# A change to a kernel

A Trainium2 kernel in raw Bass. Each change is traced through the code before it is run; then its result is given, and at the end why.

## The kernel

This version passes the check below.

~~~python
from contextlib import ExitStack
import numpy as np
import concourse.bass as bass
from concourse import mybir
F32 = mybir.dt.float32
I32 = mybir.dt.int32
BF16 = mybir.dt.bfloat16
F16 = mybir.dt.float16
ALU = mybir.AluOpType
ACT = mybir.ActivationFunctionType
P = 128
FIELDS = 40
E = 32
PER = P // E
GROUPS = FIELDS // PER
NB = 512
TILES = NB // P
HOT_GROUPS = 3
GATHERED = list(range(HOT_GROUPS, GROUPS))
EARLY_TURNS = list(range(HOT_GROUPS, PER))
TABLE_PARTS = 3
HOT_SLOTS = 3
BURSTS = [(g, c) for c in range(GROUPS) for g in range(c + 1)]
BURST_UNITS = [1 if g == c else 2 for g, c in BURSTS]
BURST_START = [sum(BURST_UNITS[:n]) for n in range(len(BURSTS))]
UNITS = sum(BURST_UNITS)
T_SLOTS = 3
PROD_SLOTS = 6
BATCHES = UNITS // 2
Z_SLOTS = E // PER
Z_BANKS = -(-BATCHES // Z_SLOTS)
Z_RING = 12
E_RING = 14
ROW_SLOTS = 10
H1_TILES = 4
H2_TILES = 2
DENSE_AT = PER * (BATCHES - (Z_BANKS - 1) * Z_SLOTS)
DIAGONAL = [[(0, 1), (1, 2), (0, 3)], [(2, 0), (3, 1), (2, 3)]]
W_PIECES = [(0, 4), (4, 6), (6, 8), (8, 10)]
assert UNITS % 2 == 0
def block_of(g, c):
    return c * (c + 1) // 2 + g
def first_unit(k, b):
    return k * UNITS + BURST_START[b]
def last_unit_with(k, c):
    b = block_of(c, GROUPS - 1)
    return first_unit(k, b) + BURST_UNITS[b] - 1
def item(k, c):
    return k * GROUPS + c
def hot_pieces(k, h, blocks):
    return [("hot", k, h, n) for n in range(blocks[h])]
def layer1_pieces(k, m):
    return [("layer1", k, m, kb) for kb in range(Z_BANKS)]
def layer2_pieces(k, m):
    return [("layer2", k, m, j) for j in range(H1_TILES)]
def layer3_pieces(k):
    return [("layer3", k, j) for j in range(H2_TILES)]
def between(k, chunks, blocks):
    at = {}
    if k == 0:
        turns = {c: block_of(0, c) - 2 for c in range(HOT_GROUPS + 1, GROUPS)}
        for c, b in turns.items():
            at.setdefault(b, []).append(("turn", 0, c))
        for h, c in zip(range(HOT_GROUPS), range(GROUPS - 1 - HOT_GROUPS, GROUPS - 1)):
            begin, room = turns[c] + 1, turns[c + 1] - turns[c] - 1
            for n, piece in enumerate(hot_pieces(1, h, blocks)):
                at.setdefault(begin + n * room // blocks[h], []).append(piece)
        at.setdefault(len(BURSTS) - 4, []).extend(("turn", 1, c) for c in EARLY_TURNS)
        return at
    plan = [(layer1_pieces(k - 1, 0), 0, 6), ([("turn", k, 4), ("turn", k, 5)], 7, 7),
            (layer1_pieces(k - 1, 1), 7, 12), (layer1_pieces(k - 1, 2), 13, 18), ([("turn", k, 6)], 18, 18),
            (layer1_pieces(k - 1, 3), 19, 24), ([("turn", k, 7)], 25, 25), ("hot", 0, 25, 29),
            (layer2_pieces(k - 1, 0), 30, 32), ([("turn", k, 8)], 33, 33), (layer2_pieces(k - 1, 1), 33, 35),
            ("hot", 1, 36, 42), ([("turn", k, 9)], 42, 42), (layer3_pieces(k - 1), 43, 44), ("hot", 2, 45, 52),
            ([("turn", k + 1, c) for c in EARLY_TURNS], 53, 53)]
    for entry in plan:
        pieces, first, last = entry[0], *entry[-2:]
        if pieces == "hot":
            pieces = hot_pieces(k + 1, entry[1], blocks) if entry[1] < HOT_GROUPS else []
        if pieces and pieces[0][1] < chunks:
            for n, piece in enumerate(pieces):
                at.setdefault(first + n * (last + 1 - first) // len(pieces), []).append(piece)
    return at
LAST_BLOCK = {}
def steps_of(chunks, blocks):
    for h in range(HOT_GROUPS):
        LAST_BLOCK[h] = blocks[h] - 1
    steps = []
    for h in range(HOT_GROUPS):
        steps += hot_pieces(0, h, blocks)
    steps.append(("turn", 0, HOT_GROUPS))
    reduced = 0
    for k in range(chunks):
        pieces = between(k, chunks, blocks)
        for b in range(len(BURSTS)):
            steps.append(("gen", k, b))
            steps += pieces.get(b, [])
            while 2 * reduced + 1 < first_unit(k, b):
                steps.append(("red", reduced))
                reduced += 1
    while reduced < chunks * BATCHES:
        steps.append(("red", reduced))
        reduced += 1
    k = chunks - 1
    steps += [("layer1", k, m, kb) for kb in range(Z_BANKS) for m in range(H1_TILES)]
    steps += layer2_pieces(k, 0) + layer2_pieces(k, 1) + layer3_pieces(k)
    hots = [n for n, s in enumerate(steps) if s[0] == "hot"]
    out = [("one_hot", *steps[n][1:]) for n in hots[:HOT_SLOTS - 1]]
    ahead = {n: ("one_hot", *steps[later][1:]) for n, later in zip(hots, hots[HOT_SLOTS - 1:])}
    for n, step in enumerate(steps):
        out.append(step)
        if n in ahead:
            out.append(ahead[n])
    return out
def use_of(step):
    kind, k = step[:2]
    if kind == "turn":
        return ("e", k, step[2]), True, True
    if kind == "hot":
        return ("e", k, step[2]), step[3] == 0, step[3] == LAST_BLOCK[step[2]]
    if kind == "layer1":
        return ("h1", k, step[2]), step[3] == 0, step[3] == Z_BANKS - 1
    if kind == "layer2":
        return ("h2", k, step[2]), step[3] == 0, step[3] == H1_TILES - 1
    if kind == "layer3":
        return ("y", k, 0), step[2] == 0, step[2] == H2_TILES - 1
    return None, False, False
def tower_kernel(nc, idx_lay, tables, w_lay, w1_lay, b1, w2, b2, w3, dense_t, ident_in, select_in, hot_ids,
                 hot_tables, row_numbers, field_blocks, out):
    batch = dense_t.shape[1]
    chunks = batch // NB
    H1, H2 = w2.shape
    M1, M2 = H1 // P, H2 // P
    GATHER = 16 * PER * TILES
    blocks = [max(field_blocks[h]) for h in range(HOT_GROUPS)]
    block_at = [sum(blocks[:h]) for h in range(HOT_GROUPS)]
    all_blocks = sum(blocks)
    assert M1 == H1_TILES and M2 == H2_TILES
    steps = steps_of(chunks, blocks)
    uses = []
    for step in steps:
        use, _, ends = use_of(step)
        if ends:
            uses.append(use)
    use_no = {use: n for n, use in enumerate(uses)}
    one_hots = [step[1:] for step in steps if step[0] == "one_hot"]
    one_hot_no = {s: n for n, s in enumerate(one_hots)}
    looked_up_to = {s: sum(o[2] < blocks[o[1]] - 1 for o in one_hots[:n + 1]) for n, s in enumerate(one_hots)}
    in_tail = {("h1", chunks - 1, m): m for m in range(M1)} | {("h2", chunks - 1, m): M1 + m for m in range(M2)}
    items = [(k, c) for k in range(chunks) for c in GATHERED]
    item_no = {kc: n for n, kc in enumerate(items)}
    hot_ids_16 = nc.dram_tensor("hot_ids_16", [chunks, HOT_GROUPS * PER * NB], F16, kind="Internal").ap()
    out_v = out.rearrange("(k b) o -> k o b", b=NB)
    dense_v = dense_t.rearrange("d (k b) -> k d b", b=NB)
    dense_rows = dense_t.shape[0]
    with ExitStack() as ctx:
        def sb(name, shape, dt=F32):
            return ctx.enter_context(nc.sbuf_tensor(name, shape, dt))
        def ps(name, shape):
            return ctx.enter_context(nc.psum_tensor(name, shape, F32))
        def sem(name):
            return ctx.enter_context(nc.semaphore(name))
        w_sb = sb("w_sb", [P, len(BURSTS), P])
        e_t = sb("e_t", [P, E_RING, NB])
        rows = sb("rows", [P, ROW_SLOTS, TILES, P])
        prod = sb("prod", [P, PROD_SLOTS, 2, NB])
        z_sb = sb("z_sb", [P, Z_RING, NB])
        w1_sb = sb("w1_sb", [P, Z_BANKS, H1])
        w2_sb = sb("w2_sb", [P, M1, H2])
        w3_sb = sb("w3_sb", [P, M2])
        b1_sb = sb("b1_sb", [P, M1])
        b2_sb = sb("b2_sb", [P, M2])
        h1_sb = sb("h1_sb", [P, M1, NB])
        h2_sb = sb("h2_sb", [P, M2, NB])
        y_sb = sb("y_sb", [1, NB])
        idx = sb("idx", [P, batch // P, FIELDS], I32)
        ident = sb("ident", [P, P])
        select = sb("select", [P, 2 * E - PER])
        tables_16 = sb("tables_16", [P, all_blocks, TABLE_PARTS, PER, E], BF16)
        row_number = sb("row_number", [P, max(blocks)])
        hot_sb = sb("hot_sb", [P, HOT_GROUPS * PER, NB], F16)
        one_hot = sb("one_hot", [P, HOT_SLOTS, PER, NB], BF16)
        hot_cols = HOT_GROUPS * PER * batch // P
        ids_raw = sb("ids_raw", [P, hot_cols], I32)
        ids_half = sb("ids_half", [P, hot_cols], F16)
        z_flat = z_sb[:, :, :].rearrange("p s b -> p (s b)")
        table_cols = PER * E
        assert 2 * max(blocks) * table_cols + sum(blocks) * table_cols <= Z_RING * NB
        tables_raw = z_flat[:, 0:all_blocks * table_cols].rearrange("p (v f) -> p v f", f=table_cols)
        rest_at = all_blocks * table_cols
        tables_rest = z_flat[:, rest_at:rest_at + max(blocks) * table_cols].rearrange("p (v f) -> p v f", f=table_cols)
        table_parts = tables_16[:, :, :, :, :].rearrange("p v s f e -> p s v (f e)")
        t_ps = ps("t_ps", [P, 2 * T_SLOTS, NB])
        z_ps = ps("z_ps", [P, NB])
        x_ps = ps("x_ps", [P, NB])
        idx_loaded = sem("idx_loaded")
        selects_loaded = sem("selects_loaded")
        w_loaded = [sem(f"w_loaded{n}") for n in range(len(W_PIECES))]
        consts = sem("consts")
        hot_ids_raw = sem("hot_ids_raw")
        tables_loaded = [sem(f"tables_loaded{h}") for h in range(HOT_GROUPS)]
        numbers_loaded = sem("numbers_loaded")
        table_copied = sem("table_copied")
        table_split = sem("table_split")
        ids_halved = sem("ids_halved")
        ids_kept = sem("ids_kept")
        hot_ids_loaded = sem("hot_ids_loaded")
        one_hot_made = sem("one_hot_made")
        looked_up = sem("looked_up")
        gathered = [sem(f"gathered{s}") for s in range(ROW_SLOTS)]
        x_made = sem("x_made")
        x_taken = sem("x_taken")
        gen_done = sem("gen_done")
        mult_done = sem("mult_done")
        red_done = sem("red_done")
        z_read = sem("z_read")
        dense_loaded = sem("dense_loaded")
        stored = sem("stored")
        CONSTS = 16 * 5
        block = ctx.enter_context(nc.Block())
        def bank_of(use):
            return t_ps[:, in_tail[use], :] if use in in_tail else x_ps[:, :]
        def e_slot(k, c):
            return item(k, c) % E_RING
        @block.sync
        def _(sp):
            sp.dma_start(idx[:, :, :], idx_lay).then_inc(idx_loaded, 16)
            for n, (first, last) in enumerate(W_PIECES):
                a, b = block_of(0, first), block_of(0, last)
                sp.dma_start(w_sb[:, a:b, :], w_lay[:, a:b, :]).then_inc(w_loaded[n], 16)
                if n == 0:
                    sp.wait_ge(ids_halved, 1)
                    sp.dma_start(hot_ids_16.rearrange("k n -> (k n)").rearrange("(p n) -> p n", p=P),
                                 ids_half[:, :]).then_inc(ids_kept, 16)
                    sp.wait_ge(ids_kept, 16)
                    sp.dma_start(hot_sb[:, :, :], hot_ids_16[0].unsqueeze(0).broadcast_to(
                        [P, HOT_GROUPS * PER * NB]).rearrange("p (f b) -> p f b", b=NB)).then_inc(hot_ids_loaded, 16)
            sp.dma_start(w1_sb[:, :, :], w1_lay).then_inc(consts, 16)
            sp.dma_start(b1_sb[:, :], b1).then_inc(consts, 16)
            sp.dma_start(b2_sb[:, :], b2).then_inc(consts, 16)
            sp.dma_start(w3_sb[:, :], w3).then_inc(consts, 16)
            sp.dma_start(w2_sb[:, :, :], w2.rearrange("(m p) n -> p m n", p=P)).then_inc(consts, 16)
            for step in steps:
                kind, k = step[:2]
                if kind == "one_hot" and step[2:] == (HOT_GROUPS - 1, blocks[-1] - 1) and k + 1 < chunks:
                    sp.wait_ge(one_hot_made, one_hot_no[step[1:]] + 1)
                    sp.dma_start(hot_sb[:, :, :], hot_ids_16[k + 1].unsqueeze(0).broadcast_to(
                        [P, HOT_GROUPS * PER * NB]).rearrange("p (f b) -> p f b", b=NB)).then_inc(hot_ids_loaded, 16)
                elif kind == "red" and step[1] % BATCHES == BATCHES - 1:
                    chunk = step[1] // BATCHES
                    bank = chunk * Z_BANKS + Z_BANKS - 1
                    sp.wait_ge(z_read, bank + 1)
                    sp.dma_start(z_sb[DENSE_AT:DENSE_AT + dense_rows, bank % Z_RING, :],
                                 dense_v[chunk]).then_inc(dense_loaded, 16)
                elif kind == "layer3" and step[2] == M2 - 1:
                    sp.wait_ge(x_taken, use_no["y", k, 0] + 1)
                    sp.dma_start(out_v[k], y_sb[:, :]).then_inc(stored, 16)
            sp.wait_ge(stored, chunks * 16)
        @block.gpsimd
        def _(pool):
            pool.wait_ge(idx_loaded, 16)
            for n, (k, c) in enumerate(items):
                slot = n % ROW_SLOTS
                if n >= ROW_SLOTS:
                    pool.wait_ge(x_made, use_no["e", *items[n - ROW_SLOTS]] + 1)
                for t in range(TILES):
                    for f in range(PER):
                        pool.indirect_dma_start(
                            out=rows[:, slot, t, E * f:E * f + E], out_offset=None,
                            in_=tables[PER * c + f],
                            in_offset=bass.IndirectOffsetOnAxis(
                                ap=idx[:, k * TILES + t, PER * c + f:PER * c + f + 1], axis=0),
                        ).then_inc(gathered[slot], 16)
        @block.scalar
        def _(act):
            act.dma_start(ids_raw[:, :], hot_ids).then_inc(hot_ids_raw, 16)
            for h in range(HOT_GROUPS):
                at = slice(block_at[h], block_at[h] + blocks[h])
                act.dma_start(tables_raw[:, at, :], hot_tables[:, at, :]).then_inc(tables_loaded[h], 16)
                if h == 0:
                    act.dma_start(row_number[:, :], row_numbers).then_inc(numbers_loaded, 16)
                    act.dma_start(ident[:, :], ident_in).then_inc(selects_loaded, 16)
                    act.dma_start(select[:, :], select_in).then_inc(selects_loaded, 16)
            act.wait_ge(hot_ids_raw, 16)
            nc.scalar.copy(ids_half[:, :], ids_raw[:, :]).then_inc(ids_halved, 1)
            for h in range(HOT_GROUPS):
                at = slice(block_at[h], block_at[h] + blocks[h])
                act.wait_ge(tables_loaded[h], 16)
                nc.scalar.copy(table_parts[:, 0, at], tables_raw[:, at, :]).then_inc(table_copied, 1)
                act.wait_ge(table_split, 2 * h + 1)
                nc.scalar.copy(table_parts[:, 1, at], tables_rest[:, 0:blocks[h], :]).then_inc(table_copied, 1)
            for step in steps:
                kind, k = step[:2]
                use, _, ends = use_of(step)
                if ends:
                    act.wait_ge(x_made, use_no[use] + 1)
                if kind in ("turn", "hot") and ends:
                    c = step[2]
                    if item(k, c) >= E_RING:
                        before = divmod(item(k, c) - E_RING, GROUPS)
                        act.wait_ge(mult_done, last_unit_with(*before) + 1)
                    nc.scalar.copy(e_t[:, e_slot(k, c), :], x_ps[:, :]).then_inc(x_taken, 1)
                elif kind == "layer1" and ends:
                    m = step[2]
                    if k == 0 and m == 0:
                        act.wait_ge(consts, CONSTS)
                    nc.scalar.activation(h1_sb[:, m, :], bank_of(use), ACT.Relu,
                                         bias=b1_sb[:, m:m + 1]).then_inc(x_taken, 1)
                elif kind == "layer2" and ends:
                    m = step[2]
                    nc.scalar.activation(h2_sb[:, m, :], bank_of(use), ACT.Relu,
                                         bias=b2_sb[:, m:m + 1]).then_inc(x_taken, 1)
                elif kind == "layer3" and ends:
                    if k:
                        act.wait_ge(stored, k * 16)
                    nc.scalar.copy(y_sb[:, :], x_ps[0:1, :]).then_inc(x_taken, 1)
                elif kind == "red":
                    chunk, r = divmod(step[1], BATCHES)
                    if r % Z_SLOTS == Z_SLOTS - 1 or r == BATCHES - 1:
                        bank = chunk * Z_BANKS + r // Z_SLOTS
                        act.wait_ge(red_done, step[1] + 1)
                        if bank >= Z_RING:
                            act.wait_ge(x_made, use_no["h1", (bank - Z_RING) // Z_BANKS, M1 - 1] + 1)
                        elif bank == 0:
                            act.wait_ge(table_split, 2 * HOT_GROUPS)
                        nc.scalar.copy(z_sb[:, bank % Z_RING, :], z_ps[:, :]).then_inc(z_read, 1)
        @block.vector
        def _(dve):
            for h in range(HOT_GROUPS):
                at = slice(block_at[h], block_at[h] + blocks[h])
                dve.wait_ge(table_copied, 2 * h + 1)
                if h:
                    dve.wait_ge(table_split, 2 * h)
                nc.vector.tensor_tensor(tables_rest[:, 0:blocks[h], :], tables_raw[:, at, :], table_parts[:, 0, at],
                                        ALU.subtract).then_inc(table_split, 1)
                dve.wait_ge(table_copied, 2 * h + 2)
                dve.wait_ge(table_split, 2 * h + 1)
                nc.vector.tensor_tensor(table_parts[:, 2, at], tables_rest[:, 0:blocks[h], :], table_parts[:, 1, at],
                                        ALU.subtract).then_inc(table_split, 1)
            dve.wait_ge(numbers_loaded, 16)
            for step in steps:
                kind, k = step[:2]
                if kind == "one_hot":
                    _, _, h, n = step
                    number = one_hot_no[step[1:]]
                    if h == 0 and n == 0:
                        dve.wait_ge(hot_ids_loaded, 16 * (k + 1))
                    if number >= HOT_SLOTS:
                        _, old_h, old_n = old = one_hots[number - HOT_SLOTS]
                        if old_n == blocks[old_h] - 1:
                            dve.wait_ge(x_made, use_no["e", old[0], old_h] + 1)
                        else:
                            dve.wait_ge(looked_up, looked_up_to[old])
                    used = sum(b > n for b in field_blocks[h])
                    nc.vector.tensor_scalar(one_hot[:, number % HOT_SLOTS, 0:used, :],
                                            hot_sb[:, PER * h:PER * h + used, :], row_number[:, n:n + 1], None,
                                            op0=ALU.is_equal).then_inc(one_hot_made, 1)
                elif kind == "gen":
                    b = step[2]
                    g, c = BURSTS[b]
                    if BURST_START[b] == 0 or BURSTS[b - 1][1] != c:
                        dve.wait_ge(x_taken, use_no["e", k, c] + 1)
                    for u in range(first_unit(k, b), first_unit(k, b) + BURST_UNITS[b]):
                        dve.wait_ge(gen_done, u + 1)
                        if u >= PROD_SLOTS:
                            dve.wait_ge(red_done, (u - PROD_SLOTS) // 2 + 1)
                        at = 2 * (u % T_SLOTS)
                        nc.vector.tensor_tensor(
                            prod[:, u % PROD_SLOTS, :, :], t_ps[:, at:at + 2, :],
                            e_t[:, e_slot(k, c), :].unsqueeze(1).broadcast_to([P, 2, NB]),
                            ALU.mult).then_inc(mult_done, 1)
        @block.tensor
        def _(pe):
            def open_bank(use):
                n = use_no[use]
                if use in in_tail:
                    pe.wait_ge(mult_done, chunks * UNITS)
                elif n > 0:
                    pe.wait_ge(x_taken, max(m for m, u in enumerate(uses[:n]) if u not in in_tail) + 1)
            def look_up(step):
                _, k, h, n = step
                use, first, ends = use_of(step)
                if first:
                    open_bank(use)
                    if k == 0:
                        pe.wait_ge(table_split, 2 * h + 2)
                number = one_hot_no[step[1:]]
                pe.wait_ge(one_hot_made, number + 1)
                used = sum(b > n for b in field_blocks[h])
                for part in range(TABLE_PARTS):
                    for f in range(used):
                        mm = nc.tensor.matmul(x_ps[E * f:E * f + E, :], tables_16[:, block_at[h] + n, part, f, :],
                                              one_hot[:, number % HOT_SLOTS, f, :],
                                              start=(n == 0 and part == 0),
                                              stop=(n == field_blocks[h][f] - 1 and part == TABLE_PARTS - 1))
                if ends:
                    mm.then_inc(x_made, 1)
                else:
                    mm.then_inc(looked_up, 1)
            def turn(step):
                _, k, c = step
                use, _, _ = use_of(step)
                open_bank(use)
                slot, rounds = item_no[k, c] % ROW_SLOTS, item_no[k, c] // ROW_SLOTS
                pe.wait_ge(gathered[slot], (rounds + 1) * GATHER)
                for t in range(TILES):
                    mm = nc.tensor.transpose(x_ps[:, t * P:(t + 1) * P], rows[:, slot, t, :], ident[:, :])
                mm.then_inc(x_made, 1)
            def gen(k, b):
                g, c = BURSTS[b]
                u = first_unit(k, b)
                if k == 0:
                    for n, (first, _) in enumerate(W_PIECES):
                        if b == block_of(0, first):
                            pe.wait_ge(w_loaded[n], 16)
                if g == c:
                    pe.wait_ge(x_taken, use_no["e", k, c] + 1)
                if u >= T_SLOTS:
                    pe.wait_ge(mult_done, u - T_SLOTS + 1)
                at = 2 * (u % T_SLOTS)
                if g == c:
                    for half in range(2):
                        part = slice(P // 2 * half, P // 2 * half + P // 2)
                        mm = nc.tensor.matmul(t_ps[:, at + half, :], w_sb[part, b, :], e_t[part, e_slot(k, g), :],
                                              start=True, stop=True)
                    mm.then_inc(gen_done, 1)
                    return
                for r in range(PER):
                    if r == 2:
                        mm.then_inc(gen_done, 1)
                        if u + 1 >= T_SLOTS:
                            pe.wait_ge(mult_done, u + 1 - T_SLOTS + 1)
                        at = 2 * ((u + 1) % T_SLOTS)
                    part = slice(E * r, E * r + E)
                    mm = nc.tensor.matmul(t_ps[:, at + r % 2, :], w_sb[part, b, :], e_t[part, e_slot(k, g), :],
                                          start=True, stop=True)
                mm.then_inc(gen_done, 1)
            def red(n):
                chunk, r = divmod(n, BATCHES)
                s = r % Z_SLOTS
                if s == 0 and n > 0:
                    pe.wait_ge(z_read, chunk * Z_BANKS + r // Z_SLOTS)
                pe.wait_ge(mult_done, 2 * n + 2)
                for q in range(PER):
                    u = 2 * n + q // 2
                    mm = nc.tensor.matmul(z_ps[E * q:E * q + E, :], select[:, E - PER - PER * s:2 * E - PER - PER * s],
                                          prod[:, u % PROD_SLOTS, q % 2, :],
                                          start=(s == 0), stop=(s == Z_SLOTS - 1 or r == BATCHES - 1))
                mm.then_inc(red_done, 1)
            def layer1(step):
                _, k, m, kb = step
                use, first, ends = use_of(step)
                if first:
                    open_bank(use)
                    if k == 0 and m == 0:
                        pe.wait_ge(consts, CONSTS)
                bank = k * Z_BANKS + kb
                if m == 0:
                    pe.wait_ge(z_read, bank + 1)
                    if kb == Z_BANKS - 1:
                        pe.wait_ge(dense_loaded, 16 * (k + 1))
                into = bank_of(use)
                for q in range(PER):
                    mm = nc.tensor.matmul(into[E * q:E * q + E, :], w1_sb[:, kb, m * P + E * q:m * P + E * q + E],
                                          z_sb[:, bank % Z_RING, :], start=first, stop=ends)
                if ends:
                    mm.then_inc(x_made, 1)
            def layer2(step):
                _, k, m, j = step
                use, first, ends = use_of(step)
                if first:
                    open_bank(use)
                pe.wait_ge(x_taken, use_no["h1", k, j] + 1)
                into = bank_of(use)
                for q in range(PER):
                    mm = nc.tensor.matmul(into[E * q:E * q + E, :], w2_sb[:, j, m * P + E * q:m * P + E * q + E],
                                          h1_sb[:, j, :], start=first, stop=ends)
                if ends:
                    mm.then_inc(x_made, 1)
            def layer3(step):
                _, k, j = step
                use, first, ends = use_of(step)
                if first:
                    open_bank(use)
                pe.wait_ge(x_taken, use_no["h2", k, j] + 1)
                mm = nc.tensor.matmul(x_ps[0:1, :], w3_sb[:, j:j + 1], h2_sb[:, j, :], start=first, stop=ends)
                if ends:
                    mm.then_inc(x_made, 1)
            pe.wait_ge(selects_loaded, 2 * 16)
            for step in steps:
                kind = step[0]
                if kind == "hot":
                    look_up(step)
                elif kind == "turn":
                    turn(step)
                elif kind == "gen":
                    gen(step[1], step[2])
                elif kind == "red":
                    red(step[1])
                elif kind == "layer1":
                    layer1(step)
                elif kind == "layer2":
                    layer2(step)
                elif kind == "layer3":
                    layer3(step)
def kernel(**inputs):
    import concourse.bacc as bacc
    from concourse.bass_utils import run_bass_kernel_spmd
    nc = bacc.Bacc("TRN2", target_bir_lowering=False, num_devices=1)
    arrays = {}
    def give(name, a):
        a = np.ascontiguousarray(a)
        arrays[name] = a
        return nc.dram_tensor(name, a.shape, mybir.dt.from_np(a.dtype), kind="ExternalInput").ap()
    def pair(i, j):
        return i * FIELDS - i * (i + 1) // 2 + j - i - 1
    def columns(name):
        return np.asarray(inputs[name]).reshape(-1, P).T
    table_rows = [inputs[f"tbl_{f}"].shape[0] for f in range(FIELDS)]
    hot = sorted(range(FIELDS), key=lambda f: table_rows[f])[:HOT_GROUPS * PER]
    hot = [f for h in range(HOT_GROUPS) for f in sorted(hot[PER * h:PER * h + PER], key=lambda f: -table_rows[f])]
    order = hot + [f for f in range(FIELDS) if f not in hot]
    field_blocks = [[-(-table_rows[f] // P) for f in hot[PER * h:PER * h + PER]] for h in range(HOT_GROUPS)]
    blocks = [max(b) for b in field_blocks]
    w = np.asarray(inputs["L0_rec_W"])
    w_top1 = np.asarray(inputs["W_top1"])
    w_lay = np.zeros((P, len(BURSTS), PER, E), w.dtype)
    w1_lay = np.zeros((P, Z_BANKS, w_top1.shape[1]), w_top1.dtype)
    def place(b, tile, source, target):
        i, j = order[source], order[target]
        w_pair = w[pair(i, j)] if i < j else w[pair(j, i)].T
        at, slot = source % PER * E, target % PER
        w_lay[at:at + E, b, slot, :] = w_pair
        n = 2 * BURST_START[b] + tile
        r, q = divmod(n, PER)
        w1_lay[E * q + PER * (r % Z_SLOTS) + slot, r // Z_SLOTS] = w_top1[pair(min(i, j), max(i, j))]
    for b, (g, c) in enumerate(BURSTS):
        if g < c:
            for r in range(PER):
                for slot in range(PER):
                    place(b, r, PER * g + r, PER * c + slot)
        else:
            for tile, edges in enumerate(DIAGONAL):
                for source, target in edges:
                    place(b, tile, PER * c + source, PER * c + target)
    pairs = w.shape[0]
    dense = np.asarray(inputs["dense_ctx"])
    w1_lay[DENSE_AT:DENSE_AT + dense.shape[1], -1] = w_top1[pairs:]
    select = np.zeros((P, 2 * E - PER), np.float32)
    select[np.arange(P), E - PER + np.arange(P) // E] = 1.0
    ids_all = np.asarray(inputs["ids"])[:, order]
    idx_lay = ids_all.reshape(-1, P, FIELDS).transpose(1, 0, 2)
    hot_tables = np.zeros((P, sum(blocks), PER, E), np.asarray(inputs["tbl_0"]).dtype)
    for n, f in enumerate(hot):
        h, place_in = divmod(n, PER)
        table = np.zeros((blocks[h] * P, E), hot_tables.dtype)
        table[:table_rows[f]] = np.asarray(inputs[f"tbl_{f}"])
        at = sum(blocks[:h])
        hot_tables[:, at:at + blocks[h], place_in, :] = table.reshape(blocks[h], P, E).transpose(1, 0, 2)
    hot_ids = ids_all[:, 0:len(hot)].reshape(-1, NB, len(hot)).transpose(0, 2, 1).reshape(P, -1)
    row_numbers = (np.arange(max(blocks))[None, :] * P + np.arange(P)[:, None]).astype(np.float32)
    tables = [None if f in hot else give(f"tbl_{f}", inputs[f"tbl_{f}"]) for f in order]
    args = [
        give("w_lay", w_lay.reshape(P, len(BURSTS), P)), give("w1_lay", w1_lay), give("b1_lay", columns("b_top1")),
        give("W_top2", inputs["W_top2"]), give("b2_lay", columns("b_top2")), give("w3_lay", columns("W_top3")),
        give("dense_t", dense.T), give("ident_lay", np.eye(P, dtype=np.float32)),
        give("select_lay", select), give("hot_ids", hot_ids),
        give("hot_tables", hot_tables.reshape(P, sum(blocks), PER * E)), give("row_numbers", row_numbers),
    ]
    idx_in = give("idx_lay", idx_lay)
    batch = inputs["ids"].shape[0]
    out = nc.dram_tensor("y", (batch, 1), F32, kind="ExternalOutput").ap()
    tower_kernel(nc, idx_in, tables, *args, field_blocks, out)
    r = run_bass_kernel_spmd(nc, [arrays], core_ids=[0])
    return r.results[0]["y"]
~~~

## The check

Each version is built for the chip and then run in the instruction-level simulator with its race detector on. The run must end, and the outputs must be finite and agree with the reference within bounds. A version can fail by a data race, a semaphore race, a deadlock, NaN or inf, wrong values, a read of memory that it has not written, or a refusal by the build. The simulator fills memory that was never written with NaN and refuses most reads of bytes that still belong to an earlier tile. The race detector takes semaphore waits and drains, with what follows from them, as order. Queue order serves between TensorE's matmuls and transposes, except in the row-tile case below; on another engine it does not order a compute instruction's write after an earlier compute instruction's read, whatever the distance. It also counts as data races, when nothing orders them, two engines on one PSUM bank and 32-partition quadrant, reads included; two matmuls from different row tiles of one tiling mode into one bank and quadrant; and two Pool instructions in which different Q7 cores both read or both write the same 16 partitions, the cores being counted from each operand's start partition. A wait on an engine's compute instruction covers its earlier compute instructions. Most reads of SBUF or PSUM bytes last written under another tensor's name are refused, padding included.

## Change 1, to the kernel above

~~~diff
--- before.py
+++ after.py
@@ -20,31 +20,39 @@
 EARLY_TURNS = list(range(HOT_GROUPS, PER))
 TABLE_PARTS = 3
 HOT_SLOTS = 3
-BURSTS = [(g, c) for c in range(GROUPS) for g in range(c + 1)]
-BURST_UNITS = [1 if g == c else 2 for g, c in BURSTS]
-BURST_START = [sum(BURST_UNITS[:n]) for n in range(len(BURSTS))]
-UNITS = sum(BURST_UNITS)
+BURSTS = [(0, 1), (0, 2), (1, 2), (0, 0)]
+for _c in range(3, GROUPS):
+    BURSTS += [(_g, _c) for _g in range(_c)] + [(_c - 1, _c - 1)] * (_c % 2)
+BEGIN = [BURSTS.index((0, c)) if c else 0 for c in range(GROUPS)]
+UNITS = 2 * len(BURSTS)
 T_SLOTS = 3
 PROD_SLOTS = 6
-BATCHES = UNITS // 2
+BATCHES = len(BURSTS)
 Z_SLOTS = E // PER
 Z_BANKS = -(-BATCHES // Z_SLOTS)
-Z_RING = 12
+Z_RING = 10
 E_RING = 14
 ROW_SLOTS = 10
 H1_TILES = 4
 H2_TILES = 2
 DENSE_AT = PER * (BATCHES - (Z_BANKS - 1) * Z_SLOTS)
-DIAGONAL = [[(0, 1), (1, 2), (0, 3)], [(2, 0), (3, 1), (2, 3)]]
+INNER = [{0: [(0, 1), (0, 2), (0, 3)], 1: [(1, 2), (1, 3), (2, 3)]},
+         {2: [(2, 0), (2, 1), (2, 3)], 3: [(3, 0), (3, 1), (0, 1)]}]
+FOLD = [[3, 2, 2, 3], [0, 1, 1, 0]]
+FOLD_COPIES = [[(0, 3, 1), (1, 2, 1), (2, 2, 2)], [(0, 0, 2), (2, 1, 1), (3, 0, 1)]]
+FOLD_RING = 4
 W_PIECES = [(0, 4), (4, 6), (6, 8), (8, 10)]
-assert UNITS % 2 == 0
-def block_of(g, c):
-    return c * (c + 1) // 2 + g
+def begin_of(c):
+    return BEGIN[c] if c < GROUPS else len(BURSTS)
 def first_unit(k, b):
-    return k * UNITS + BURST_START[b]
+    return k * UNITS + 2 * b
 def last_unit_with(k, c):
-    b = block_of(c, GROUPS - 1)
-    return first_unit(k, b) + BURST_UNITS[b] - 1
+    b = max(n for n, (g, to) in enumerate(BURSTS) if c in (g, to) or (g == to == c - 1))
+    return first_unit(k, b) + 1
+def inner_at(c):
+    return BURSTS.index((c - c % 2, c - c % 2))
+def fold_slot(k, c):
+    return E_RING + item(k, c) % FOLD_RING
 def item(k, c):
     return k * GROUPS + c
 def hot_pieces(k, h, blocks):
@@ -58,7 +66,7 @@
 def between(k, chunks, blocks):
     at = {}
     if k == 0:
-        turns = {c: block_of(0, c) - 2 for c in range(HOT_GROUPS + 1, GROUPS)}
+        turns = {c: begin_of(c) - 2 for c in range(HOT_GROUPS + 1, GROUPS)}
         for c, b in turns.items():
             at.setdefault(b, []).append(("turn", 0, c))
         for h, c in zip(range(HOT_GROUPS), range(GROUPS - 1 - HOT_GROUPS, GROUPS - 1)):
@@ -67,12 +75,12 @@
                 at.setdefault(begin + n * room // blocks[h], []).append(piece)
         at.setdefault(len(BURSTS) - 4, []).extend(("turn", 1, c) for c in EARLY_TURNS)
         return at
-    plan = [(layer1_pieces(k - 1, 0), 0, 6), ([("turn", k, 4), ("turn", k, 5)], 7, 7),
-            (layer1_pieces(k - 1, 1), 7, 12), (layer1_pieces(k - 1, 2), 13, 18), ([("turn", k, 6)], 18, 18),
-            (layer1_pieces(k - 1, 3), 19, 24), ([("turn", k, 7)], 25, 25), ("hot", 0, 25, 29),
-            (layer2_pieces(k - 1, 0), 30, 32), ([("turn", k, 8)], 33, 33), (layer2_pieces(k - 1, 1), 33, 35),
-            ("hot", 1, 36, 42), ([("turn", k, 9)], 42, 42), (layer3_pieces(k - 1), 43, 44), ("hot", 2, 45, 52),
-            ([("turn", k + 1, c) for c in EARLY_TURNS], 53, 53)]
+    plan = [(layer1_pieces(k - 1, 0), 0, 5), ([("turn", k, 4)], 6, 6),
+            (layer1_pieces(k - 1, 1), 7, 10), ([("turn", k, 5)], 10, 10), (layer1_pieces(k - 1, 2), 11, 15),
+            ([("turn", k, 6)], 16, 16), (layer1_pieces(k - 1, 3), 17, 21), ([("turn", k, 7)], 22, 22),
+            ("hot", 0, 22, 26), (layer2_pieces(k - 1, 0), 27, 29), ([("turn", k, 8)], 30, 30),
+            (layer2_pieces(k - 1, 1), 30, 32), ("hot", 1, 33, 38), ([("turn", k, 9)], 38, 38),
+            (layer3_pieces(k - 1), 39, 40), ("hot", 2, 41, 47), ([("turn", k + 1, c) for c in EARLY_TURNS], 48, 48)]
     for entry in plan:
         pieces, first, last = entry[0], *entry[-2:]
         if pieces == "hot":
@@ -143,6 +151,7 @@
         if ends:
             uses.append(use)
     use_no = {use: n for n, use in enumerate(uses)}
+    folds = [use[1:] for use in uses if use[0] == "e"]
     one_hots = [step[1:] for step in steps if step[0] == "one_hot"]
     one_hot_no = {s: n for n, s in enumerate(one_hots)}
     looked_up_to = {s: sum(o[2] < blocks[o[1]] - 1 for o in one_hots[:n + 1]) for n, s in enumerate(one_hots)}
@@ -161,7 +170,7 @@
         def sem(name):
             return ctx.enter_context(nc.semaphore(name))
         w_sb = sb("w_sb", [P, len(BURSTS), P])
-        e_t = sb("e_t", [P, E_RING, NB])
+        e_t = sb("e_t", [P, E_RING + FOLD_RING, NB])
         rows = sb("rows", [P, ROW_SLOTS, TILES, P])
         prod = sb("prod", [P, PROD_SLOTS, 2, NB])
         z_sb = sb("z_sb", [P, Z_RING, NB])
@@ -185,7 +194,7 @@
         ids_half = sb("ids_half", [P, hot_cols], F16)
         z_flat = z_sb[:, :, :].rearrange("p s b -> p (s b)")
         table_cols = PER * E
-        assert 2 * max(blocks) * table_cols + sum(blocks) * table_cols <= Z_RING * NB
+        assert (max(blocks) + sum(blocks)) * table_cols <= Z_RING * NB
         tables_raw = z_flat[:, 0:all_blocks * table_cols].rearrange("p (v f) -> p v f", f=table_cols)
         rest_at = all_blocks * table_cols
         tables_rest = z_flat[:, rest_at:rest_at + max(blocks) * table_cols].rearrange("p (v f) -> p v f", f=table_cols)
@@ -211,6 +220,7 @@
         x_made = sem("x_made")
         x_taken = sem("x_taken")
         gen_done = sem("gen_done")
+        folded = sem("folded")
         mult_done = sem("mult_done")
         red_done = sem("red_done")
         z_read = sem("z_read")
@@ -222,11 +232,14 @@
             return t_ps[:, in_tail[use], :] if use in in_tail else x_ps[:, :]
         def e_slot(k, c):
             return item(k, c) % E_RING
+        def folds_to(k, c):
+            done = [kc for kc in folds[:folds.index((k, c)) + 1]]
+            return 16 * sum(len(FOLD_COPIES[of % 2]) for _, of in done)
         @block.sync
         def _(sp):
             sp.dma_start(idx[:, :, :], idx_lay).then_inc(idx_loaded, 16)
             for n, (first, last) in enumerate(W_PIECES):
-                a, b = block_of(0, first), block_of(0, last)
+                a, b = begin_of(first), begin_of(last)
                 sp.dma_start(w_sb[:, a:b, :], w_lay[:, a:b, :]).then_inc(w_loaded[n], 16)
                 if n == 0:
                     sp.wait_ge(ids_halved, 1)
@@ -246,6 +259,15 @@
                     sp.wait_ge(one_hot_made, one_hot_no[step[1:]] + 1)
                     sp.dma_start(hot_sb[:, :, :], hot_ids_16[k + 1].unsqueeze(0).broadcast_to(
                         [P, HOT_GROUPS * PER * NB]).rearrange("p (f b) -> p f b", b=NB)).then_inc(hot_ids_loaded, 16)
+                elif kind in ("turn", "hot") and use_of(step)[2]:
+                    c = step[2]
+                    sp.wait_ge(x_taken, use_no["e", k, c] + 1)
+                    if item(k, c) >= FOLD_RING:
+                        old_k, old_c = divmod(item(k, c) - FOLD_RING, GROUPS)
+                        sp.wait_ge(mult_done, first_unit(old_k, inner_at(old_c)) + 2)
+                    for to, source, count in FOLD_COPIES[c % 2]:
+                        sp.dma_start(e_t[E * to:E * (to + count), fold_slot(k, c), :],
+                                     e_t[E * source:E * (source + count), e_slot(k, c), :]).then_inc(folded, 16)
                 elif kind == "red" and step[1] % BATCHES == BATCHES - 1:
                     chunk = step[1] // BATCHES
                     bank = chunk * Z_BANKS + Z_BANKS - 1
@@ -358,17 +380,23 @@
                 elif kind == "gen":
                     b = step[2]
                     g, c = BURSTS[b]
-                    if BURST_START[b] == 0 or BURSTS[b - 1][1] != c:
+                    if g == c:
+                        dve.wait_ge(folded, folds_to(k, c + 1))
+                    elif g == 0:
                         dve.wait_ge(x_taken, use_no["e", k, c] + 1)
-                    for u in range(first_unit(k, b), first_unit(k, b) + BURST_UNITS[b]):
+                    for half in range(2):
+                        u = first_unit(k, b) + half
                         dve.wait_ge(gen_done, u + 1)
                         if u >= PROD_SLOTS:
                             dve.wait_ge(red_done, (u - PROD_SLOTS) // 2 + 1)
                         at = 2 * (u % T_SLOTS)
-                        nc.vector.tensor_tensor(
-                            prod[:, u % PROD_SLOTS, :, :], t_ps[:, at:at + 2, :],
-                            e_t[:, e_slot(k, c), :].unsqueeze(1).broadcast_to([P, 2, NB]),
-                            ALU.mult).then_inc(mult_done, 1)
+                        if g == c:
+                            near, far = e_slot(k, c + half), fold_slot(k, c + half)
+                            by = e_t[:, near:far + 1:far - near, :]
+                        else:
+                            by = e_t[:, e_slot(k, c), :].unsqueeze(1).broadcast_to([P, 2, NB])
+                        nc.vector.tensor_tensor(prod[:, u % PROD_SLOTS, :, :], t_ps[:, at:at + 2, :], by,
+                                                ALU.mult).then_inc(mult_done, 1)
         @block.tensor
         def _(pe):
             def open_bank(use):
@@ -411,30 +439,30 @@
                 u = first_unit(k, b)
                 if k == 0:
                     for n, (first, _) in enumerate(W_PIECES):
-                        if b == block_of(0, first):
+                        if b == begin_of(first):
                             pe.wait_ge(w_loaded[n], 16)
                 if g == c:
-                    pe.wait_ge(x_taken, use_no["e", k, c] + 1)
-                if u >= T_SLOTS:
-                    pe.wait_ge(mult_done, u - T_SLOTS + 1)
-                at = 2 * (u % T_SLOTS)
-                if g == c:
-                    for half in range(2):
-                        part = slice(P // 2 * half, P // 2 * half + P // 2)
-                        mm = nc.tensor.matmul(t_ps[:, at + half, :], w_sb[part, b, :], e_t[part, e_slot(k, g), :],
+                    pe.wait_ge(folded, folds_to(k, c + 1))
+                elif c == g + 1:
+                    pe.wait_ge(x_taken, use_no["e", k, g] + 1)
+                for r in range(PER):
+                    if r % 2 == 0:
+                        if u + r // 2 >= T_SLOTS:
+                            pe.wait_ge(mult_done, u + r // 2 - T_SLOTS + 1)
+                        at = 2 * ((u + r // 2) % T_SLOTS)
+                    part = slice(E * r, E * r + E)
+                    if g < c:
+                        mm = nc.tensor.matmul(t_ps[:, at + r % 2, :], w_sb[part, b, :], e_t[part, e_slot(k, g), :],
                                               start=True, stop=True)
-                    mm.then_inc(gen_done, 1)
-                    return
-                for r in range(PER):
-                    if r == 2:
+                    else:
+                        near, far = e_slot(k, c + r // 2), fold_slot(k, c + r // 2)
+                        for side in range(2):
+                            source = far if (r, side) in ((1, 0), (3, 1)) else near
+                            cols = slice(P // 2 * side, P // 2 * side + P // 2)
+                            mm = nc.tensor.matmul(t_ps[cols, at + r % 2, :], w_sb[part, b, cols], e_t[part, source, :],
+                                                  start=True, stop=True)
+                    if r % 2:
                         mm.then_inc(gen_done, 1)
-                        if u + 1 >= T_SLOTS:
-                            pe.wait_ge(mult_done, u + 1 - T_SLOTS + 1)
-                        at = 2 * ((u + 1) % T_SLOTS)
-                    part = slice(E * r, E * r + E)
-                    mm = nc.tensor.matmul(t_ps[:, at + r % 2, :], w_sb[part, b, :], e_t[part, e_slot(k, g), :],
-                                          start=True, stop=True)
-                mm.then_inc(gen_done, 1)
             def red(n):
                 chunk, r = divmod(n, BATCHES)
                 s = r % Z_SLOTS
@@ -526,23 +554,22 @@
     w_top1 = np.asarray(inputs["W_top1"])
     w_lay = np.zeros((P, len(BURSTS), PER, E), w.dtype)
     w1_lay = np.zeros((P, Z_BANKS, w_top1.shape[1]), w_top1.dtype)
-    def place(b, tile, source, target):
+    def place(b, tile, source, target, slot):
         i, j = order[source], order[target]
         w_pair = w[pair(i, j)] if i < j else w[pair(j, i)].T
-        at, slot = source % PER * E, target % PER
-        w_lay[at:at + E, b, slot, :] = w_pair
-        n = 2 * BURST_START[b] + tile
-        r, q = divmod(n, PER)
-        w1_lay[E * q + PER * (r % Z_SLOTS) + slot, r // Z_SLOTS] = w_top1[pair(min(i, j), max(i, j))]
+        w_lay[E * tile:E * tile + E, b, slot, :] = w_pair
+        w1_lay[E * tile + PER * (b % Z_SLOTS) + slot, b // Z_SLOTS] = w_top1[pair(min(i, j), max(i, j))]
     for b, (g, c) in enumerate(BURSTS):
         if g < c:
             for r in range(PER):
                 for slot in range(PER):
-                    place(b, r, PER * g + r, PER * c + slot)
+                    place(b, r, PER * g + r, PER * c + slot, slot)
         else:
-            for tile, edges in enumerate(DIAGONAL):
-                for source, target in edges:
-                    place(b, tile, PER * c + source, PER * c + target)
+            for half in range(2):
+                for r, edges in INNER[half].items():
+                    for source, target in edges:
+                        slot = target if source == r else FOLD[half].index(target, 0 if half == 0 else 2)
+                        place(b, r, PER * (c + half) + source, PER * (c + half) + target, slot)
     pairs = w.shape[0]
     dense = np.asarray(inputs["dense_ctx"])
     w1_lay[DENSE_AT:DENSE_AT + dense.shape[1], -1] = w_top1[pairs:]
~~~

### Trace

1. The diff, hunk by hunk.
- Constants: `BURSTS` reordered, with one inner burst per pair of groups; `UNITS`, `BATCHES`, `BEGIN`; `Z_RING` 12 to 10; fold tables, `FOLD_RING = 4`.
- `between`: `begin_of` turn places, and a new plan for k >= 1.
- `folds`: the e uses in use order.
- Buffers: `e_t` 14 to 18 slots; table assert loosened.
- Semaphore `folded`; helper `folds_to`.
- SP: W pieces by `begin_of`; fold DMAs from `e_slot` to `fold_slot`, with waits on `x_taken` and `mult_done`.
- DVE: inner bursts wait on `folded` and multiply by a two-slot view of `e_t`.
- PE `gen`: inner bursts use row tile r and column halves, reading near or far slots.
- Host: `place` takes a slot and fills by `FOLD`.

2. Burst order. Indices 0 to 3 are (0,1), (0,2), (1,2), (0,0). Then c=3 takes 4-6 and (2,2) is 7; c=4 takes 8-11; c=5 takes 12-16 and (4,4) is 17; c=6 takes 18-23; c=7 takes 24-30 and (6,6) is 31; c=8 takes 32-39; c=9 takes 40-48 and (8,8) is 49. There are 50 bursts and 100 units, so `Z_BANKS` = 7 and `DENSE_AT` = 8, both unchanged. `begin_of` at 4, 6, 8, 10 gives 8, 18, 32, 50, so the W pieces cover every burst once.

3. Space. `e_t` adds 8192 bytes per partition, `z_sb` drops 4096, and `w_sb` drops 5 × 512 = 2560: net +1536. The terms that depend on the batch and on `all_blocks` are not printed, so the total cannot be formed. The growth is small.

4. Operands. Does the strided view `e_t[:, near:far + 1:far - near, :]` hold two slots? `near` is at most 13 and `far` at least 14, so the step is positive and exactly two slots result. Both matmul operands start at partition 32r, and the outputs start at partition 0 or 64. In one unit, bank `at + r % 2` receives only one r, so different row tiles do not meet in a bank within it. Reuse of the bank waits for `mult_done`. That closes.

5. z ring of 10. Bank 10 is chunk 1's fourth bank, copied after red 81. That red needs 163 < 100 + 2b, hence b = 32. ACT waits for x_made of ("h1", 0, 3), whose pieces end by burst 21 of chunk 1. Bank 17 likewise waits for chunk 1's layer 1, which runs early in chunk 2. No cycle there.

6. Slot reuse in `e_t`. `last_unit_with(0, 0)` gives burst 40, and c=8 and c=9 give burst 49 through `g == to == c - 1` or membership. Fold reads of an e slot precede the inner multiply, because DVE waits on `folded` first, and the inner multiply is not later than the last unit. ACT's overwrite is therefore ordered after the fold reads, provided `folded` means what it counts.

7. Does `folded` mean what it counts? Each item issues three DMAs, adding 48. Burst 3 waits for `folds_to(0, 1)` = 96. The steps before chunk 0's gens are hot 0, hot 1, hot 2 and turn 3, so SP may already have issued the folds of items 2 and 3 by then. All increment one semaphore. The Trainium skill's DMA page says that completion is not FIFO per issuing engine, and that two in-flight DMAs sharing a semaphore can fill each other's count. So 96 can be reached with part of item 1's fold missing. This is a possible semaphore race, with a data race on the fold slot behind it. It stays open as a fault.

8. Fold slot reuse, first trips. SP at item 4 (turn 0,4, placed after burst 8 - 2 = 6) has old item 0, with `inner_at(0)` = 3, and waits for `mult_done` 2*3 + 2 = 8. Burst 3 precedes burst 6, and it needs only folds of items 0 and 1, issued earlier. Item 5, after burst 10, waits for the same 8. Item 6, after burst 16, has old item 2: burst 7, value 16, and its folds 2 and 3 are issued. These pass.

9. Middle trip. In `between` at k=0, `turns[6]` = 16 and `turns[7]` = 22. The zip pairs h=0 with c=6: begin = 17, room = 5, so the pieces of hot (1,0) lie at 17 + n*5//blocks, at most 21. Thus in `steps` hot (1,0) ends before ("turn", 0, 7), which is placed at burst 22. Item (1,0) is 10.

SP handles hot (1,0)'s last piece: `sp.wait_ge(mult_done, first_unit(old_k, inner_at(old_c)) + 2)` with `divmod(10 - 4, 10)` = (0, 6). `inner_at(6)` is burst 31, so the wait is for `mult_done` >= 64.

10. Can `mult_done` reach 64 while SP stands there? Units 62 and 63 are burst (6,6). PE's gen for it executes `pe.wait_ge(folded, folds_to(k, c + 1))`, that is `folds_to(0, 7)`. In use order the e uses are (0,0) to (0,6), (1,0), (0,7): nine items, hence 16*27 = 432. SP has issued folds for items 0 to 6 only, at most 7 × 48 = 336. The remaining 96 come from SP's fold of (1,0), behind this very wait, and of (0,7), later still in SP's program.

No other engine increments `folded`. DVE also waits on `folded` before the multiplies of burst 31. SP therefore waits for mult 64, which waits for folds that only SP can issue after its wait. PE keeps running until burst 31 and stops there.

11. Is hot (1,0) surely in the steps? The k=0 branch appends `hot_pieces(1, h, blocks)` without a test on `chunks`, so the cycle does not depend on a chunk-1 condition. The number of blocks moves the last piece only between 17 and 21, always before 22. No data or timing can remove the cycle.

12. Remaining places. The host's `place` gives W rows `E * tile` and z rows by burst, matching unit order. In INNER half 0, r=0 uses target as slot, and r=1's (1,2) takes slot 1 or 2 through `FOLD`; values matter only if the run ends. The assert (max + sum) × 128 <= 5120 depends on the unprinted table sizes.

13. Weighing. The shared `folded` count is a possible C at burst 3, earlier in time but dependent on how DMA completions interleave. The cycle in steps 9 and 10 is certain on every schedule: SP holds the fold of item 7 behind a wait on the burst that needs that fold. The forecast is a deadlock, with the semaphore race as the main alternative.

Verdict before the run: it deadlocks (chance of passing: 2 in 100).

### Result

The version failed with a semaphore race.

~~~text
SemaphoreRace: SP (I-86) increments semaphore 132:folded from 192 to 208 and is not ordered after PE (I-3854)'s wait for it >= 192, which can be met by SP (I-77) (incremented it to 112), SP (I-78) (incremented it to 128), SP (I-79) (incremented it to 144), SP (I-81) (incremented it to 160), SP (I-82) (incremented it to 176), SP (I-83) (incremented it to 192) and also by SP (I-78) (incremented it to 128), SP (I-79) (incremented it to 144), SP (I-81) (incremented it to 160), SP (I-82) (incremented it to 176), SP (I-83) (incremented it to 192) and this update: on hardware the wait may pass after either.
~~~

## Trying a fix

Step 7 found the shared count: PE's wait for 192 before burst (2,2) covers items 0 to 3, while I-86 belongs to item 4. A semaphore per fold slot cures it. Folding in item order at odd (0, c) bursts also removes the cycle of steps 9 and 10.

~~~diff
--- before.py
+++ after.py
@@ -152,5 +152,4 @@
             uses.append(use)
     use_no = {use: n for n, use in enumerate(uses)}
-    folds = [use[1:] for use in uses if use[0] == "e"]
     one_hots = [step[1:] for step in steps if step[0] == "one_hot"]
     one_hot_no = {s: n for n, s in enumerate(one_hots)}
@@ -221,5 +220,5 @@
         x_taken = sem("x_taken")
         gen_done = sem("gen_done")
-        folded = sem("folded")
+        folded = [sem(f"folded{s}") for s in range(FOLD_RING)]
         mult_done = sem("mult_done")
         red_done = sem("red_done")
@@ -234,6 +233,5 @@
             return item(k, c) % E_RING
         def folds_to(k, c):
-            done = [kc for kc in folds[:folds.index((k, c)) + 1]]
-            return 16 * sum(len(FOLD_COPIES[of % 2]) for _, of in done)
+            return 16 * len(FOLD_COPIES[c % 2]) * (item(k, c) // FOLD_RING + 1)
         @block.sync
         def _(sp):
@@ -260,13 +258,15 @@
                     sp.dma_start(hot_sb[:, :, :], hot_ids_16[k + 1].unsqueeze(0).broadcast_to(
                         [P, HOT_GROUPS * PER * NB]).rearrange("p (f b) -> p f b", b=NB)).then_inc(hot_ids_loaded, 16)
-                elif kind in ("turn", "hot") and use_of(step)[2]:
-                    c = step[2]
-                    sp.wait_ge(x_taken, use_no["e", k, c] + 1)
-                    if item(k, c) >= FOLD_RING:
-                        old_k, old_c = divmod(item(k, c) - FOLD_RING, GROUPS)
-                        sp.wait_ge(mult_done, first_unit(old_k, inner_at(old_c)) + 2)
-                    for to, source, count in FOLD_COPIES[c % 2]:
-                        sp.dma_start(e_t[E * to:E * (to + count), fold_slot(k, c), :],
-                                     e_t[E * source:E * (source + count), e_slot(k, c), :]).then_inc(folded, 16)
+                elif kind == "gen" and BURSTS[step[2]][0] == 0 and BURSTS[step[2]][1] % 2 == 1:
+                    odd = BURSTS[step[2]][1]
+                    for c in (odd - 1, odd):
+                        sp.wait_ge(x_taken, use_no["e", k, c] + 1)
+                        if item(k, c) >= FOLD_RING:
+                            old_k, old_c = divmod(item(k, c) - FOLD_RING, GROUPS)
+                            sp.wait_ge(mult_done, first_unit(old_k, inner_at(old_c)) + 2)
+                        for to, source, count in FOLD_COPIES[c % 2]:
+                            sp.dma_start(e_t[E * to:E * (to + count), fold_slot(k, c), :],
+                                         e_t[E * source:E * (source + count), e_slot(k, c), :]).then_inc(
+                                             folded[fold_slot(k, c) - E_RING], 16)
                 elif kind == "red" and step[1] % BATCHES == BATCHES - 1:
                     chunk = step[1] // BATCHES
@@ -382,5 +382,6 @@
                     g, c = BURSTS[b]
                     if g == c:
-                        dve.wait_ge(folded, folds_to(k, c + 1))
+                        for of in (c, c + 1):
+                            dve.wait_ge(folded[fold_slot(k, of) - E_RING], folds_to(k, of))
                     elif g == 0:
                         dve.wait_ge(x_taken, use_no["e", k, c] + 1)
@@ -443,5 +444,6 @@
                             pe.wait_ge(w_loaded[n], 16)
                 if g == c:
-                    pe.wait_ge(folded, folds_to(k, c + 1))
+                    for of in (c, c + 1):
+                        pe.wait_ge(folded[fold_slot(k, of) - E_RING], folds_to(k, of))
                 elif c == g + 1:
                     pe.wait_ge(x_taken, use_no["e", k, g] + 1)
~~~

Each slot counts 48 per item. Its next increments follow the mult_done wait for the old inner burst, which PE and DVE enter only after their folded waits. Folds now follow item order, and every wait of SP at a (0, odd) burst names earlier steps, so the cycle closes. Three more semaphores are needed and no more SBUF. The fold tables match the host's pairs when recounted; an unseen fault in values or bank order remains the main risk. Chance of passing: 88 in 100.

The patched version passed the check.

The pass confirms that the separate counts and the new order of SP's program clear the check together; neither hunk was run alone, so the cycle of steps 9 and 10 was never seen to hang, and the patched version was not run on a chip. The patch cures the fault. An even item's fold now stands in SP's program at the odd group's (0, c) burst instead of at its own turn or lookup; SP does not wait for that burst itself. Where the try says that "the cycle closes", the cycle is broken, not formed.

## Why change 1 failed

The rule is in the message and settled for a wait for at least a count: an increment that the wait did not count is safe when ordered after the wait, or after the increments counted. The next item's first copy was neither. Before the change no such copies existed: the inner bursts read `e_t` directly behind `x_taken`.

The second fault falls under another rule: a queue must not hold, behind a wait, the work on which that wait depends.

A chip could be harmed: the Trainium skill's DMA page says that DMAs sharing a semaphore can fill each other's count and that completion is not FIFO. An inner burst could read a fold not yet landed (not run).

The trace in hindsight. Step 7 found the right semaphore and rule, but applied them at burst 3 with 96, and step 13 ranked the result as "dependent on how DMA completions interleave". The check judges missing order, not a particular interleaving. Step 8 had already written the deciding facts: item 4's fold needs only `mult_done` 8 and its turn comes after burst 6. Setting those beside burst 7's wait gives the reported pair, well before burst 31. The message does not name step 7's overlap at burst 3.

Step 12 misread `place`: for r=1 the edge (1, 2) has `source == r`, so its slot is the target, 2; in half 0 only (2, 3) goes through `FOLD`, to slot 0. That had no part in the failure.

The cycle of steps 9 and 10 holds in the code of the failing version, but the race was reported first. In the patched version items 6 and 7 are folded at burst 24, and item 10 only at burst 0 of chunk 1.

To carry over. When a semaphore counts increments that can be in flight together, check for each wait whether every increment that it does not count is ordered after it or after the increments it counts, and weigh that pair by where it is met in the program. A certain deadlock further on does not come first.
